# A change to a kernel

A Trainium2 kernel in raw Bass. Each change is traced through the code before it is run; then its result is given, and at the end why.

## The inputs

From the reference program:

~~~python
kernel_name = 'mk_prb_d4_jaxref_r8_578ae8'
~~~

The reference program's inputs, by name, type and shape:

~~~text
L0_attn_x: float32 [8, 512, 128]
L0_attn_Wq: float32 [128, 128]
L0_attn_bq: float32 [128]
L0_attn_Wk: float32 [128, 128]
L0_attn_bk: float32 [128]
L0_attn_Wv: float32 [128, 128]
L0_attn_bv: float32 [128]
L0_attn_temperature: float32 [16, 1, 1]
L0_ffn_w_gate: int32 [384, 128]
L0_ffn_w_up: int32 [384, 128]
L0_ffn_w_down: int32 [128, 384]
L1_attn_Wq: float32 [128, 128]
L1_attn_bq: float32 [128]
L1_attn_Wk: float32 [128, 128]
L1_attn_bk: float32 [128]
L1_attn_Wv: float32 [128, 128]
L1_attn_bv: float32 [128]
L1_attn_Wo: float32 [128, 128]
L1_attn_bo: float32 [128]
L1_ffn_r1_w: float32 [64, 134]
L1_ffn_r1_b: float32 [64]
L1_ffn_r2_w: float32 [32, 64]
L1_ffn_w_up: float32 [32, 512, 128]
L1_ffn_w_down: float32 [32, 128, 256]
L1_ffn_a_up: float32 [16, 256, 128]
L1_ffn_a_down: float32 [16, 128, 128]
L2_attn_Wq: float32 [128, 128]
L2_attn_Wk: float32 [128, 128]
L2_attn_Wv: float32 [128, 128]
L2_attn_Wm1: float32 [32, 128]
L2_attn_bm1: float32 [32]
L2_attn_Wm2: float32 [16, 32]
L2_attn_bm2: float32 [16]
L2_attn_Wproj: float32 [128, 128]
L2_attn_Wfc: float32 [512, 128]
L2_attn_Wcp: float32 [128, 512]
L2_ffn_w_g: float32 [8, 128]
L2_ffn_c_fc: float32 [8, 128, 512]
L2_ffn_c_proj: float32 [8, 512, 128]
L3_attn_Wq: float32 [128, 128]
L3_attn_Wk: float32 [128, 128]
L3_attn_Wv: float32 [128, 128]
L3_attn_Wb: float32 [128, 4]
L3_attn_conv_q_w: float32 [128, 4]
L3_attn_conv_k_w: float32 [128, 4]
L3_attn_conv_v_w: float32 [128, 4]
L3_attn_ms_w3: float32 [128, 3]
L3_attn_ms_w15: float32 [128, 15]
L3_attn_ms_w31: float32 [128, 31]
L3_attn_kernel_mix_w: float32 [96, 32]
L3_attn_channel_mixer_w: float32 [128, 128]
L3_attn_fusion_w1: float32 [140, 256]
L3_attn_fusion_b1: float32 [256]
L3_attn_fusion_w2: float32 [256, 12]
L3_attn_fusion_b2: float32 [12]
L3_attn_o_norm_w: float32 [32]
L3_attn_Wo: float32 [128, 128]
L3_ffn_v_first: float32 [4, 256, 128]
L3_ffn_capital_shares: float32 [3]
L3_ffn_ln1_w: float32 [128]
L3_ffn_ln1_b: float32 [128]
L3_ffn_ln2_w: float32 [128]
L3_ffn_ln2_b: float32 [128]
L3_ffn_Wr: float32 [128, 128]
L3_ffn_Wv: float32 [128, 128]
L3_ffn_Wo: float32 [128, 128]
L3_ffn_Ws: float32 [128, 128]
L3_ffn_K_rwkv: float32 [2, 128, 512]
L3_ffn_V_rwkv: float32 [2, 512, 128]
L3_ffn_conf_rwkv: float32 [2, 128]
L3_ffn_W1: float32 [128, 128]
L3_ffn_W2: float32 [128, 128]
L3_ffn_W3: float32 [128, 128]
L3_ffn_conf_trans: float32 [128]
L3_ffn_w_diff: float32 [128]
L3_ffn_W_aff: float32 [128, 3]
L3_ffn_W_bridge: float32 [128, 128]
~~~

## The kernel

This version passes the check below. Parts that the changes do not touch are left out, as marked.

~~~python
import itertools
from contextlib import ExitStack
import numpy as np
import concourse.bass as bass
from concourse import mybir
F32 = mybir.dt.float32
I32 = mybir.dt.int32
U32 = mybir.dt.uint32
BF16 = mybir.dt.bfloat16
ALU = mybir.AluOpType
ACT = mybir.ActivationFunctionType
AX = mybir.AxisListType
NB, T, C = 8, 512, 128
# ... lines 14 to 18 left out
class Core:
    def __init__(self, nc, ctx):
        self.nc, self.ctx, self.sems = nc, ctx, []
    def sb(self, name, shape, dt=F32):
        return self.ctx.enter_context(self.nc.sbuf_tensor(name, shape, dt))
    def ps(self, name, shape, dt=F32):
        return self.ctx.enter_context(self.nc.psum_tensor(name, shape, dt))
    def sem(self, name):
        self.sems.append(self.nc.alloc_semaphore(name))
        return self.sems[-1]
# ... lines 29 to 37 left out
def layer_norm(nc, g, tag, src, dst, dst_T, scale=1.0, bias=None, by_row=False, ahead=None):
    ctx = ExitStack()
    with ctx:
# ... lines 41 to 43 left out
        ps = k.ps(f"ln{tag}_ps", [128, 3, T])
        var_ready, std_ready, rstd_ready, xn_ready, last_ready, turned, copied = (g.sem(f"ln{tag}_{n}") for n in (
# ... lines 46 to 50 left out
        with nc.Block() as block:
# ... lines 52 to 72 left out
            def _(a):
                a.wait_ge(var_ready, 1)
                a.activation(std[:], var[:], ACT.Sqrt).then_inc(std_ready, 1)
                for b in range(NB):
                    a.wait_ge(turned, b + 1)
# ... lines 78 to 81 left out
            def _(pe):
                for b in range(NB):
# ... lines 84 to 90 left out
                    m.then_inc(turned, 1)
# ... lines 92 to 110 left out
def spill_left(sp, rows, parts, sem):
    for part, t, n in LEFT_COPIES:
        sp.dma_start(rows[:, t:t + n], parts[:, part].unsqueeze(1).broadcast_to([128, n, T])).then_inc(sem, 16)
# ... lines 114 to 120 left out
def attention0(nc, g, w):
    ctx = ExitStack()
    with ctx:
# ... lines 124 to 134 left out
        with c1:
            k1 = Core(nc, c1)
# ... lines 137 to 146 left out
            with nc.Block() as block:
# ... lines 148 to 173 left out
                def _(v):
# ... lines 175 to 184 left out
                    def second(b):
# ... lines 186 to 189 left out
                        v.tensor_tensor(rest[:, s], KV[:, s], parts[:, b % NR, 0], ALU.subtract).then_inc(S["second_rest"], 1)
                    def third(b):
                        s = b % 2
                        v.wait_ge(S["second_cast"], b + 1)
                        v.tensor_tensor(rest[:, s], rest[:, s], parts[:, b % NR, 1], ALU.subtract).then_inc(S["third_rest"], 1)
# ... lines 195 to 204 left out
                def _(a):
                    def first(b):
# ... lines 207 to 209 left out
                        a.copy(parts[:, b % NR, 0], KV[:, b % 2]).then_inc(S["first_cast"], 1)
                    a.wait_ge(g.a0_loaded, 7 * 16)
                    first(0)
                    for b in range(NB):
# ... lines 214 to 218 left out
                        a.copy(parts[:, b % NR, 1], rest[:, s]).then_inc(S["second_cast"], 1)
# ... lines 220 to 232 left out
        ps_s = [k.ps(f"a0_scores{i}", [128, 2, T]) for i in range(3)]
        ps_o = [k.ps(f"a0_out{i}", [128, T]) for i in range(2)]
        S = {n: g.sem(f"a0_{n}") for n in (
            "zeroed", "scores_ready", "max_ready", "exp_ready", "scale_ready", "used", "added")}
# ... lines 237 to 247 left out
        with nc.Block() as block:
# ... lines 249 to 255 left out
            def _(v):
# ... lines 257 to 272 left out
                def add_out(b, s):
                    v.wait_ge(S["used"], b * NRD + NRD)
                    xr = g.X[:, b].rearrange("p r c -> p (r c)")
                    v.tensor_tensor(xr, xr, ps_o[s][:], ALU.add).then_inc(S["added"], 1)
# ... lines 277 to 342 left out
def ffn0(nc, g, w):
    NH = 3
    ctx = ExitStack()
    with ctx:
# ... lines 347 to 353 left out
        ps_o = [k.ps(f"f0_o{i}", [128, T]) for i in range(2)]
        S = {n: g.sem(f"f0_{n}") for n in ("weights", "gu", "sig", "h", "out", "added")}
        with nc.Block() as block:
            @block.vector
            def _(v):
# ... lines 359 to 365 left out
                def add(b):
                    v.wait_ge(S["out"], b + 1)
                    xb = g.X[:, b].rearrange("p r c -> p (r c)")
                    v.tensor_tensor(xb, xb, ps_o[b % 2][:], ALU.add).then_inc(S["added"], 1)
# ... lines 370 to 416 left out
def project1(nc, g, weights, weights_loaded, rows_q, rows_k, v_rows, scatter):
    c1 = ExitStack()
    with c1:
        k1 = Core(nc, c1)
# ... lines 421 to 425 left out
        ps_r = [k1.ps(f"a1_proj{i}", [128, 2, T]) for i in range(2)]
        ps_v = [k1.ps(f"a1_proj_v{i}", [128, T]) for i in range(2)]
        S = {n: g.sem(f"a1p_{n}") for n in ("projected", "rot_read", "v_done", "v_read",
                                            "parts_ready")}
# ... lines 430 to 487 left out
def attention_rows1(nc, k, w, rows_q, rows_k, v_rows):
    KR = HD * TERMS
    A = {"bo": k.sb("a1_bo", [128, C]), "Wo": k.sb("a1_Wo", [128, 2, C]), "pickZ": k.sb("a1_pickZ", [128, 16]),
         "Qh": k.sb("a1_Qh", [128, 2, 8, T], BF16), "Kh": k.sb("a1_Kh", [128, 2, 8, T], BF16),
         "Vb": k.sb("a1_V", [128, 2, R, C]),
         "loaded": nc.alloc_semaphore("a1_loaded"), "ones": nc.alloc_semaphore("a1_ones"),
         "v_loaded": [nc.alloc_semaphore(f"a1_v_loaded{s}") for s in range(2)],
         "rows": [[nc.alloc_semaphore(f"a1_rows{s}{hf}") for hf in range(2)] for s in range(2)]}
# ... lines 496 to 503 left out
    def ahead(sp):
        load(sp, 0, 0, 0)
        load(sp, 0, 0, 1)
        for x in range(2):
            for n in range(3):
                p = 64 * x + KR + n
                sp.dma_start(A["Kh"][p:p + 1].rearrange("o s p t -> o (s p) t"), w["ones_row"]).then_inc(A["ones"], 16)
        load_v(sp, 0, 0)
        sp.dma_start(A["bo"][:], w["L1_attn_bo"].unsqueeze(0).broadcast_to([128, C])).then_inc(A["loaded"], 16)
        sp.dma_start(A["Wo"][:], w["L1_Wo"]).then_inc(A["loaded"], 16)
        sp.dma_start(A["pickZ"][:], w["L1_pickZ"]).then_inc(A["loaded"], 16)
        load(sp, 1, 1, 0)
    A["load"], A["load_v"], A["ahead"] = load, load_v, ahead
    return A
def attend1(nc, g, A, gather):
# ... lines 519 to 525 left out
    with ctx:
# ... lines 527 to 540 left out
        ps_s = [k.ps(f"a1_scores{i}", [128, T]) for i in range(2)]
        ps_o = k.ps("a1_out", [128, T])
        ps_p = k.ps("a1_proj", [128, T])
        S = {n: g.sem(f"a1_{n}") for n in (
            "v_ready", "first_scores", "max_ready", "max_turned", "max_copied",
            "max_split", "max_spilled", "max_moved", "scores_ready", "exp_ready", "used", "oz_copied", "z_turned",
            "rz_ready", "rz_wide", "spread", "out_ready", "y_ready", "y_read", "bo_added")}
# ... lines 548 to 559 left out
        with nc.Block() as block:
# ... lines 561 to 706 left out
            def _(a):
                def copy_max(m, first=False):
# ... lines 709 to 711 left out
                    a.copy(maxT[:], ps_p[0:NM, 0:128]).then_inc(S["max_copied"], 1)
                def copy_out(m, hf):
                    a.wait_ge(S["used"], (m + 1) * NRD)
                    a.copy(OZ[:, hf], ps_o[:]).then_inc(S["oz_copied"], 1)
# ... lines 716 to 871 left out
def turn_rows(nc, g, tag, src, dst, E):
    ctx = ExitStack()
    with ctx:
        k = Core(nc, ctx)
        ps = [k.ps(f"{tag}_turned{i}", [E, T]) for i in range(3)]
        turned, read_a, read_v = (g.sem(f"{tag}_{n}") for n in ("turned", "read_a", "read_v"))
        def spread(b):
            return (dst[:, b].rearrange("e (p r) -> e r p", r=R), ps[b % 3][:].rearrange("e (r p) -> e r p", r=R))
        with nc.Block() as block:
            @block.tensor
            def _(pe):
                for b in range(NB):
# ... lines 884 to 887 left out
                    m.then_inc(turned, 1)
            @block.scalar
            def _(a):
                for b in range(0, NB, 2):
                    a.wait_ge(turned, b + 1)
                    out, in_ = spread(b)
                    a.copy(out, in_).then_inc(read_a, 1)
            @block.vector
            def _(v):
                for b in range(1, NB, 2):
                    v.wait_ge(turned, b + 1)
                    out, in_ = spread(b)
                    v.tensor_copy(out, in_).then_inc(read_v, 1)
def route1(nc, g, w, tops, idx_put, idx_get, ahead):
# ... lines 902 to 905 left out
    with ctx:
        k = Core(nc, ctx)
        NT = NB * R
# ... lines 909 to 917 left out
        with c1:
            k1 = Core(nc, c1)
# ... lines 920 to 929 left out
            S = {n: g.sem(f"f1_{n}") for n in ("loaded", "abs_ready", "sums", "roots", "stats_ready", "turned", "stT_ready",
# ... lines 931 to 933 left out
            with nc.Block() as block:
# ... lines 935 to 969 left out
                def _(a):
                    def features(b):
                        a.wait_ge(S["turned"], b + 1)
                        if b >= 2:
                            a.wait_ge(S["h_done"], b - 1)
                        a.copy(stT[:, b % 2], ps_t[b % 2][:]).then_inc(S["stT_ready"], 1)
# ... lines 976 to 994 left out
                def _(pe):
                    def turn(b):
# ... lines 997 to 1002 left out
                        m.then_inc(S["turned"], 1)
# ... lines 1004 to 1029 left out
        with c2:
# ... lines 1031 to 1034 left out
            with nc.Block() as block:
                @block.vector
                def _(v):
                    v.tensor_reduce(q[:], P[:], AX.X, ALU.max)
                    v.drain()
                    v.tensor_tensor(P[:], P[:], bc(q[:], SH), ALU.subtract).then_inc(sub, 1)
# ... lines 1041 to 1066 left out
        with c3:
            k3 = Core(nc, c3)
            NQ = 4
            LQ = NTOK // NQ
            ST = k3.sb("f1_ST", [NE, NB, T])
            turn_rows(nc, g, "f1_score", P[:].rearrange("p (b r) e -> p b r e", r=R), ST, NE)
            SQ, eqm, pre, D = (k3.sb(f"f1_{n}", [128, LQ]) for n in ("SQ", "eqm", "pre", "D"))
# ... lines 1074 to 1078 left out
            ps_c = k3.ps("f1_ps_c", [128, 4])
# ... lines 1080 to 1082 left out
            with nc.Block() as block:
# ... lines 1084 to 1091 left out
                def _(v):
# ... lines 1093 to 1130 left out
                    v.scalar_tensor_tensor(D[:], pre[:], off[:], D[:], ALU.add, ALU.mult).then_inc(S["D_ready"], 1)
# ... lines 1132 to 1144 left out
                def _(pe):
                    pe.wait_ge(S["spread"], 7 * 16)
                    with pe.Fori(0, 30) as i:
                        pe.wait_ge(S["count_ready"], i + 1)
                        pe.matmul(ps_c[:, 0:1], fold[:], cnt[:], start=True, stop=True).then_inc(S["folded"], 1)
# ... lines 1150 to 1160 left out
def experts1(nc, g, w, ahead):
# ... lines 1162 to 1165 left out
    with ctx:
# ... lines 1167 to 1180 left out
        S = {n: g.sem(f"f1e_{n}") for n in ("x_turned", "xT_ready", "gu_done", "sg_ready", "h_ready", "y_done", "y_ready")}
        loaded = [g.sem(f"f1e_loaded{i}") for i in range(NL)]
        adapter = [g.sem(f"f1e_adapter{i}") for i in range(NL // 2)]
        stored = [g.sem(f"f1e_stored{i}") for i in range(NL)]
        with nc.Block() as block:
# ... lines 1186 to 1244 left out
            def _(v):
                def turned(e):
# ... lines 1247 to 1267 left out
            def _(a):
                def out(e):
# ... lines 1270 to 1272 left out
                    a.copy(ye[:, e % NL].rearrange("p h c -> p (h c)"), ps_y[0:HALF, e % 2, 0:2 * C]).then_inc(S["y_ready"], 1)
# ... lines 1274 to 1290 left out
def layer1(nc, g, w):
    ctx = ExitStack()
    with ctx:
# ... lines 1294 to 1300 left out
        weights_loaded = nc.alloc_semaphore("a1_weights_loaded")
# ... lines 1302 to 1324 left out
def route2(nc, g, w, tops, idx_put, idx_get, mix):
    NE, CAP = 8, int(1.25 * NTOK * 2 / 8)
    NT = NB * R
    KE = 2 * NE
    ctx = ExitStack()
    with ctx:
# ... lines 1331 to 1338 left out
        with c1:
            k1 = Core(nc, c1)
            eq, rest = k1.sb("f2_eq", [128, NT, NE]), k1.sb("f2_rest", [128, NT, NE])
            ps_l = [k1.ps(f"f2_ps_l{i}", [128, NT // 2, NE]) for i in range(2)]
            S = {n: g.sem(f"f2_{n}") for n in ("loaded", "mix_loaded", "logits", "gap_ready", "exp_ready")}
            with nc.Block() as block:
# ... lines 1345 to 1351 left out
                def _(v):
# ... lines 1353 to 1358 left out
                    v.tensor_tensor(q[:], tops[1][:], tops[0][:], ALU.subtract).then_inc(S["gap_ready"], 1)
# ... lines 1360 to 1382 left out
        with c3:
# ... lines 1384 to 1393 left out
            ps_c = k3.ps("f2_ps_c", [KE, 1])
            S = {n: g.sem(f"f2p_{n}") for n in ("loaded", "total_ready", "off_ready", "D_ready", "D_turned",
                                                "hid_done", "hid_ready", "made", "taken")}
            flat = HT[:].rearrange("e b t -> e (b t)")
            with nc.Block() as block:
# ... lines 1399 to 1445 left out
                def _(pe):
# ... lines 1447 to 1470 left out
                    pe.matmul(ps_c[:], after[:], total[:], start=True, stop=True).then_inc(S["off_ready"], 1)
# ... lines 1472 to 1499 left out
        S = {n: g.sem(f"f2e_{n}") for n in ("x_turned", "xT_ready", "h_done", "r_ready", "h_ready",
                                            "y_done", "y_ready", "free")}
# ... lines 1502 to 1603 left out
def scan2(nc, g, mix, yT, scatter):
    ORDER = (0, 2, 4, 6, 1, 3, 5, 7)
    NT = len(ORDER)
    ctx = ExitStack()
    with ctx:
# ... lines 1609 to 1611 left out
        state = k.sb("a2_state", [128, NT, T])
# ... lines 1613 to 1617 left out
        S = {n: g.sem(f"a2_{n}") for n in ("gated", "expanded", "k_read", "kv_done", "scanned", "state_ready", "picked",
                                           "y_read")}
        with nc.Block() as block:
            @block.tensor
            def _(pe):
                def expand(b, n):
# ... lines 1624 to 1628 left out
                    if i >= 2:
                        pe.wait_ge(S["kv_done"], i - 1)
                        pe.wait_ge(S["scanned"], i - 1)
                        pe.wait_ge(S["state_ready"], i - 1)
# ... lines 1633 to 1637 left out
                def add_up(b, half):
                    pe.wait_ge(S["state_ready"], b * NT + half * 4 + 4)
# ... lines 1640 to 1655 left out
            def _(a):
                def copy(i):
                    a.wait_ge(S["expanded"], i + 1)
                    if i >= 2:
                        a.wait_ge(S["kv_done"], i - 1)
                    a.copy(gk_e[:, i % 2], ps_k[:]).then_inc(S["k_read"], 1)
# ... lines 1662 to 1672 left out
            def _(v):
# ... lines 1674 to 1678 left out
                def run(b, n):
# ... lines 1680 to 1685 left out
                    v.tensor_tensor(state[:, n], state[:, n], ps_q[i % 2][:], ALU.mult).then_inc(S["state_ready"], 1)
# ... lines 1687 to 1699 left out
def finish2(nc, g, weights, weights_loaded, yT, gather):
# ... lines 1701 to 1704 left out
    with ctx:
# ... lines 1706 to 1716 left out
        S = {n: g.sem(f"a2m_{n}") for n in ("y_done", "p_done", "p_read", "sq_ready", "y_added", "f_done",
                                            "f_read", "h_ready", "m_done", "m_added")}
        got = [g.sem(f"f2_got{b}") for b in range(NB)]
        with nc.Block() as block:
# ... lines 1721 to 1770 left out
            def _(a):
                def taken(b):
# ... lines 1773 to 1775 left out
                    a.copy(ypT[:, b % 2], ps_p[:]).then_inc(S["p_read"], 1)
# ... lines 1777 to 1826 left out
def layer2(nc, g, w):
    ctx = ExitStack()
    with ctx:
# ... lines 1830 to 1855 left out
        weights_loaded = nc.alloc_semaphore("a2_weights_loaded")
# ... lines 1857 to 1862 left out
def ffn3(nc, g, w):
    NT = NB * R
    NF = 4
    ctx = ExitStack()
    with ctx:
# ... lines 1868 to 1873 left out
        weights_loaded = nc.alloc_semaphore("f3_weights_loaded")
        mix_loaded = nc.alloc_semaphore("f3_mix_loaded")
        c1 = ExitStack()
        with c1:
            k1 = Core(nc, c1)
            rows = k1.sb("f3_rows", [128, NB, R, C])
            km = Core(nc, ExitStack())
            W = km.sb("f3_W", [C, 5, C])
# ... lines 1882 to 1886 left out
            layer_norm(nc, g, "3a", g.XN, rows, HT, scale=ln_cols[:, 0:1], bias=ln_cols[:, 1:2], by_row=True,
                       ahead=load_weights)
            Ws2 = km.sb("f3_Ws2", [C, C])
            rg, pr = km.sb("f3_rg", [C, 2, T]), km.sb("f3_pr", [C, 2, T])
            ps_r, ps_v, ps_s, ps_o = ([km.ps(f"f3_ps_{n}{i}", [128, T]) for i in range(2)] for n in "rvso")
            S = {n: g.sem(f"f3_{n}") for n in ("w_done", "w_ready", "r_done", "v_done", "s_done", "r_ready",
                                               "sg_ready", "p_ready", "o_done", "o_read")}
            with nc.Block() as block:
                @block.tensor
                def _(pe):
                    def inputs(b):
# ... lines 1898 to 1901 left out
                        pe.matmul(ps_r[i][:], W[:, 0], x, start=True, stop=True).then_inc(S["r_done"], 1)
                        pe.matmul(ps_v[i][:], W[:, 1], x, start=True, stop=True).then_inc(S["v_done"], 1)
                        pe.matmul(ps_s[i][:], Ws2[:], x, start=True, stop=True).then_inc(S["s_done"], 1)
                    def outputs(b):
                        pe.wait_ge(S["p_ready"], b + 1)
                        if b >= 2:
                            pe.wait_ge(S["o_read"], b - 1)
# ... lines 1909 to 1913 left out
                    pe.matmul(ps_o[0][:, 0:C], W[:, 3], W[:, 4], start=True, stop=True).then_inc(S["w_done"], 1)
# ... lines 1915 to 1921 left out
                def _(a):
                    for b in range(NB):
# ... lines 1924 to 1927 left out
                        a.activation(rg[:, i], ps_r[i][:], ACT.Sigmoid).then_inc(S["r_ready"], 1)
                        a.wait_ge(S["s_done"], b + 1)
                        a.activation(SG[:, b], ps_s[i][:], ACT.Sigmoid).then_inc(S["sg_ready"], 1)
                @block.vector
                def _(v):
# ... lines 1933 to 1939 left out
                    def add(b):
                        v.wait_ge(S["o_done"], b + 1)
                        v.tensor_tensor(g.XN[:, b], g.XN[:, b], ps_o[b % 2][:].rearrange("p (r c) -> p r c", r=R), ALU.add
                                        ).then_inc(S["o_read"], 1)
# ... lines 1944 to 1946 left out
                    v.wait_ge(S["w_done"], 1)
                    v.tensor_copy(Ws2[:], ps_o[0][:, 0:C]).then_inc(S["w_ready"], 1)
# ... lines 1949 to 1956 left out
def experts3(nc, g, weights, weights_loaded, SG, HT):
# ... lines 1958 to 1960 left out
    with ctx:
# ... lines 1962 to 1973 left out
        S = {n: g.sem(f"f3e_{n}") for n in ("bids_done", "conf_ready", "bids_read", "h_done", "g_ready", "relu_ready", "h_ready",
                                            "y_done", "yT_ready", "turned", "added")}
        with nc.Block() as block:
            @block.tensor
            def _(pe):
# ... lines 1979 to 2012 left out
                def turn(b, e):
# ... lines 2014 to 2020 left out
                    m.then_inc(S["turned"], 1)
# ... lines 2022 to 2039 left out
            def _(a):
# ... lines 2041 to 2050 left out
                def evict(b, e):
                    j = 3 * b + e
                    a.wait_ge(S["y_done"], j + 1)
                    if j >= 2:
                        a.wait_ge(S["turned"], j - 1)
                    a.copy(yT[:, j % 2], ps_y[j % 2][:]).then_inc(S["yT_ready"], 1)
# ... lines 2057 to 2067 left out
            def _(v):
# ... lines 2069 to 2076 left out
                def winners(b):
# ... lines 2078 to 2095 left out
                    v.tensor_tensor(w_, w_, top[:].unsqueeze(2).broadcast_to([128, R, 3]), ALU.is_equal)
# ... lines 2097 to 2100 left out
                def add(b, e):
                    j = 3 * b + e
                    v.wait_ge(S["turned"], j + 1)
# ... lines 2104 to 2121 left out
def attention3(nc, g, w):
    k = Core(nc, ExitStack())
    NC3 = T // 32
    with k.ctx:
        VT = k.sb("a3_VT", [C, NB, PAD3 + T])
        MS = k.sb("a3_MS", [C, NB, T])
        spill = {n: nc.dram_tensor(f"a3_spill_{n}", (NB, 128, m * T), F32, kind="Internal").ap()
                 for n, m in (("q", 1), ("ka", 2), ("vk", 2))}
        taps = k.sb("a3_taps", [C, 3 + 15 + 31])
        MK2 = k.sb("a3_MK2", [C, C])
# ... lines 2132 to 2137 stand in the diff
            kw = Core(nc, ExitStack())
            consts = [kw.sb("a3_W", [C, 4, C]), kw.sb("a3_cwr", [128, 3, 4, C]), kw.sb("a3_MKT", [C, 3, C]),
                      kw.sb("a3_CM", [C, C]), taps, kw.sb("a3_hm8", [128, 2, 8]), kw.sb("a3_sp8", [8, 2, 128]),
                      kw.sb("a3_low", [128, 32]), kw.sb("a3_incl", [128, 32])]
            consts_loaded = nc.alloc_semaphore("a3_consts_loaded")
            def load_consts(sp):
                for t, src in zip(consts, (w["L3_Wqkvb"], w["L3_cwr"].unsqueeze(0).broadcast_to([128, 3, 4, C]), w["L3_MKT"],
                                           w["L3_attn_channel_mixer_w"], w["L3_taps"], w["L3_hm8"], w["L3_sp8"],
                                           w["L3_low"], w["L3_incl32"])):
                    sp.dma_start(t[:], src).then_inc(consts_loaded, 16)
# ... lines 2148 to 2157 stand in the diff
EARLY3 = 5
def tap_sum(v, VT, taps, D, b, s):
    x, tap = VT[:, b, PAD3 - s:PAD3 - s + T], taps[:, 18 + MS3 - 1 - s:18 + MS3 - s]
# ... lines 2161 to 2166 stand in the diff
    with ctx:
        k = Core(nc, ctx)
        W, cwr, MKT, CM, taps, hm8, sp8, low, incl = consts
        We = k.sb("a3_We", [C, 3, 4, C])
        MK = k.sb("a3_MK", [C, 3, C])
        small = k.sb("a3_small", [8, 1])
        sg, y, sq = k.sb("a3_sg", [C, 3, T]), k.sb("a3_y", [C, 2, 2, T]), k.sb("a3_sq", [C, 2, T])
        beta, kb, vb = (k.sb(f"a3_{n}", [C, T]) for n in ("beta", "kb", "vb"))
        nrm, rs = k.sb("a3_nrm", [8, T]), k.sb("a3_rs", [8, T])
        ka, vk = k.sb("a3_ka", [C, 2, 2, T]), k.sb("a3_vk", [C, 2, 2, T])
# ... lines 2177 to 2181 left out
        S = {n: g.sem(f"a3a_{n}") for n in (
            "mk_done", "mk_read", "we_ready", "proj_done", "beta_done", "beta_ready", "sig_ready", "y_ready", "sq_ready",
            "sums_done", "roots_ready", "rs_ready", "spread_done", "normed", "kb_ready", "hc_ready", "quads_done",
            "masked")}
        spilled = [g.sem(f"a3a_spilled{i}") for i in range(2)]
        NSP = 7 * 16
        NLD = 9 * 16
        with nc.Block() as block:
            @block.sync
            def _(sp):
                def spill_chunks(b):
                    s = b % 2
                    sp.wait_ge(S["masked"], b + 1)
                    sp.dma_start(spill["ka"][b], ka[:, s].rearrange("p a t -> p (a t)")).then_inc(spilled[s], 16)
                    for h in range(4):
                        sp.dma_start(mats[b, h].rearrange("n c e -> c n e"),
                                     A[32 * h:32 * h + 32, s].rearrange("c (n e) -> c n e", e=32)
                                     ).then_inc(spilled[s], 16)
                for b in range(NB):
# ... lines 2201 to 2204 left out
                    sp.dma_start(spill["q"][b], y[:, s, 0]).then_inc(spilled[s], 16)
                    sp.dma_start(spill["vk"][b], vk[:, s].rearrange("p a t -> p (a t)")).then_inc(spilled[s], 16)
# ... lines 2207 to 2210 left out
            def _(pe):
# ... lines 2212 to 2234 left out
                def quads(b):
# ... lines 2236 to 2238 left out
                    for out, left, right in ((ps_a, kb[:], y[:, s, 1]), (ps_l, y[:, s, 1], y[:, s, 0])):
                        for n in range(NC3):
                            cs = slice(32 * n, 32 * n + 32)
                            for h in range(4):
                                hs = slice(32 * h, 32 * h + 32)
                                m = pe.matmul(out[hs, cs], left[hs, cs], right[hs, cs], start=True, stop=True)
                    m.then_inc(S["quads_done"], 1)
                pe.wait_ge(consts_loaded, NLD)
# ... lines 2247 to 2291 left out
            def _(v):
# ... lines 2293 to 2308 left out
                def tap(n, s):
                    col = OFF[n] + SIZE[n] - 1 - s
                    if n == 2:
                        v.tensor_scalar(G[:, s], MK[:, n], taps[:, col:col + 1], None, ALU.mult)
                    else:
                        v.scalar_tensor_tensor(G[:, s], MK[:, n], taps[:, col:col + 1], G[:, s], ALU.mult, ALU.add)
                v.memset(VT[:, :, 0:PAD3], 0.0)
                v.memset(small[:], 1e-6)
                v.wait_ge(consts_loaded, NLD)
                for n in range(3):
                    m = v.tensor_tensor(We[:, n], cwr[:, n], W[:, n].unsqueeze(1).broadcast_to([C, 4, C]), ALU.mult)
# ... lines 2320 to 2325 left out
                v.tensor_copy(MK2[:], MK[:, 2])
                for b in range(NB):
# ... lines 2328 to 2343 left out
                    v.tensor_tensor(vb[:], VT[:, b, PAD3:PAD3 + T], beta[:], ALU.mult)
                    v.wait_ge(S["spread_done"], b + 1)
                    v.tensor_tensor(y[:, s], y[:, s], ps_n[:], ALU.mult).then_inc(S["normed"], 1)
                    v.drain()
                    v.tensor_tensor(kb[:], y[:, s, 1], beta[:], ALU.mult).then_inc(S["kb_ready"], 1)
                    v.transpose(vk[:, s, 0], vb[:])
                    v.transpose(ka[:, s, 0], y[:, s, 1])
                    v.drain()
# ... lines 2352 to 2358 stand in the diff
    with ctx:
        k = Core(nc, ctx)
        M = k.sb("a3_M", [128, NG, CH, CH])
        MT = k.sb("a3_MT", [128, NG, CH, CH])
        prod = k.sb("a3_prod", [128, NG * (CH // 2) * (CH // 2)])
        ps_m = [k.ps(f"a3_ps_m{i}", [C, T]) for i in range(2)]
        S = {n: g.sem(f"a3b_{n}") for n in ("loaded", "solved", "stored", "ms_done", "ms_read")}
        with nc.Block() as block:
            @block.sync
            def _(sp):
# ... lines 2369 to 2374 stand in the diff
                                 MT[:, t].rearrange("p e c -> p (e c)")).then_inc(S["stored"], 16)
                sp.wait_ge(S["stored"], NG * 16)
            @block.vector
            def _(v):
                for b in range(NB):
                    tap_sum(v, VT, taps, D, b, MIXED3)
                v.wait_ge(S["loaded"], NG * 16)
                for j in range(1, CH - 1):
                    n = CH - 1 - j
                    pv = prod[:, 0:NG * n * j].rearrange("p (t i e) -> p t i e", i=n, e=j)
                    v.tensor_tensor(pv, M[:, :, j + 1:CH, j].unsqueeze(3).broadcast_to([128, NG, n, j]),
                                    M[:, :, j, 0:j].unsqueeze(2).broadcast_to([128, NG, n, j]), ALU.mult)
# ... lines 2387 to 2393 left out
                for s in range(MIXED3 + 1, MIXED3 + EARLY3):
                    for b in range(NB):
                        tap_sum(v, VT, taps, D, b, s)
                    v.drain()
            @block.tensor
            def _(pe):
                for b in range(NB):
                    if b >= 2:
                        pe.wait_ge(S["ms_read"], b - 1)
                    for s in range(MIXED3):
                        m = pe.matmul(ps_m[b % 2][:], G[:, s], VT[:, b, PAD3 - s:PAD3 - s + T], start=(s == 0),
                                      stop=(s == MIXED3 - 1))
                    m.then_inc(S["ms_done"], 1)
            @block.scalar
            def _(a):
# ... lines 2409 to 2425 stand in the diff
        with c1:
            k1 = Core(nc, c1)
# ... lines 2428 to 2459 stand in the diff
                            cs = slice(256 * p + 32 * n, 256 * p + 32 * n + 32)
                            for hs in heads:
                                m = pe.matmul(ps_u[p][hs, n], invT[hs, s, 8 * p + n], vk[hs, s, :, cs], start=True,
                                              stop=True)
# ... lines 2464 to 2470 stand in the diff
                            pe.wait_ge(S["o_read"], i - 1)
                        for n in range(8):
                            cs = slice(256 * p + 32 * n, 256 * p + 32 * n + 32)
                            for hs in heads:
                                pe.matmul(ps_w[p][hs, n], uw[hs, p, n, 32:64], ka[hs, s, :, cs], start=True, stop=True)
# ... lines 2476 to 2486 stand in the diff
                        a.wait_ge(S["u_done"], i + 1)
                        if i >= 2:
                            a.wait_ge(S["w_done"], i - 1)
                        a.copy(uw[:, i % 2], ps_u[i % 2][:]).then_inc(S["u_read"], 1)
                    solved(0)
                    for i in range(NHB):
# ... lines 2493 to 2573 stand in the diff
        k = Core(nc, ctx)
        W1x, W1f = k.sb("a3f_W1x", [C, 256]), k.sb("a3f_W1f", [12, 256])
        b1 = k.sb("a3f_b1", [128, 2])
        W2, b2 = k.sb("a3f_W2", [128, 2, 12]), k.sb("a3f_b2", [128, 12])
        nw, Wo = k.sb("a3f_nw", [C, 1]), k.sb("a3f_Wo", [C, C])
        eps = k.sb("a3f_eps", [128, 1])
        br = k.sb("a3f_br", [128, 2, 3, T])
# ... lines 2581 to 2592 left out
        ps_o, ps_y = k.ps("a3f_ps_o", [C, T]), k.ps("a3f_ps_y", [128, T])
        S = {n: g.sem(f"a3d_{n}") for n in (
            "loaded", "wo_ready", "turned", "br_ready", "F_ready", "F_turned", "FT_ready", "h_done", "h_ready", "l_done",
            "l_read", "diff_ready", "exp_ready", "o_ready", "sq_ready", "ss_ready", "root_ready", "on_ready", "o_turned", "oT_ready",
            "y_done", "y_read")}
        NLD = 7 * 16
        def heads(x):
            return x.rearrange("p (m d) -> p m d", d=32)
        def by_row(x):
            return x.rearrange("c (p r) -> c r p", r=R)
        with nc.Block() as block:
            @block.sync
            def _(sp):
                for t, src in ((W1x, w["L3_W1x"]), (W1f, w["L3_W1f"]), (b1, w["L3_b1"]), (W2, w["L3_W2"]),
                               (b2, w["L3_attn_fusion_b2"].unsqueeze(0).broadcast_to([128, 12])), (nw, w["L3_nw"]),
                               (Wo, w["L3_attn_Wo"])):
                    sp.dma_start(t[:], src).then_inc(S["loaded"], 16)
            @block.tensor
            def _(pe):
                def turn(b):
                    for n, x in enumerate((MS[:, b], OT[:, b], VT[:, b, PAD3:PAD3 + T])):
                        i = 3 * b + n
                        if i >= 2:
# ... lines 2616 to 2626 stand in the diff
                        pe.wait_ge(S["h_ready"], b)
                    for c in range(2):
                        pe.matmul(ps_h[:, c].rearrange("f (r p) -> f r p", r=R), W1x[:, c * 128:(c + 1) * 128],
                                  by_row(g.XT[:, b]), start=True, stop=False)
                def turn_features(b):
                    pe.wait_ge(S["F_ready"], b + 1)
                    if b:
                        pe.wait_ge(S["FT_ready"], b)
                    for r in range(R):
                        m = pe.transpose(ps_f[:, r * 128:(r + 1) * 128], F[:, r].rearrange("p n h -> p (n h)"), g.ident[:])
# ... lines 2637 to 2651 left out
                def turn_out(b):
# ... lines 2653 to 2655 left out
                    for r in range(R):
                        m = pe.transpose(ps_o[:, r * 128:(r + 1) * 128], o[:, r * 128:(r + 1) * 128], g.ident[:])
                    m.then_inc(S["o_turned"], 1)
# ... lines 2659 to 2666 left out
                pe.wait_ge(S["loaded"], NLD)
# ... lines 2668 to 2687 left out
            def _(a):
                def branches(b):
                    if b >= 2:
                        a.wait_ge(S["o_ready"], b - 1)
                    for n in range(3):
                        i = 3 * b + n
                        a.wait_ge(S["turned"], i + 1)
                        a.copy(br[:, b % 2, n], ps_t[i % 2][:]).then_inc(S["br_ready"], 1)
# ... lines 2696 to 2707 left out
                def out_turned(b):
                    a.wait_ge(S["o_turned"], b + 1)
                    if b:
                        a.wait_ge(S["y_done"], b)
                    a.copy(oT[:], ps_o[:]).then_inc(S["oT_ready"], 1)
                a.wait_ge(S["loaded"], NLD)
# ... lines 2714 to 2735 left out
            def _(v):
# ... lines 2737 to 2749 left out
                v.wait_ge(S["loaded"], NLD)
                v.tensor_scalar(Wo[:], Wo[:], nw[:], None, ALU.mult).then_inc(S["wo_ready"], 1)
                features(0)
                for b in range(NB):
# ... lines 2754 to 2756 left out
                    v.tensor_tensor(lg[:].rearrange("p (r h) n -> p r (h n)", r=R),
                                    ps_l[:].rearrange("p (r h) n -> p r (h n)", r=R),
                                    b2[:].unsqueeze(1).broadcast_to([128, R, 12]), ALU.add).then_inc(S["l_read"], 1)
# ... lines 2760 to 2775 left out
                    if b:
                        v.wait_ge(S["o_turned"], b)
# ... lines 2778 to 2793 left out
def build(nc, w, out):
    ctx = ExitStack()
    with ctx:
# ... lines 2797 to 2800 left out
        g.ident = g.sb("ident", [128, 128])
# ... lines 2802 to 2808 left out
        g.a0_loaded = nc.alloc_semaphore("a0_loaded")
        g.f0_weights = [g.sb(f"f0_wi{n}", [C, 3 * 128], I32) for n in range(3)]
        g.f0_loaded = nc.alloc_semaphore("f0_loaded")
        g.ln_cols = g.sb("f3_ln_cols", [C, 4])
        zeroed = g.sem("zeroed")
        g.slots_zeroed = nc.alloc_semaphore("slots_zeroed")
        until_l2 = ctx.enter_context(ExitStack())
        zeros = Core(nc, until_l2).sb("zeros", [128, 1280])
        loaded = g.sem("loaded")
        x_loaded = [g.sem(f"x_loaded{i}") for i in range(4)]
        x_rows = "b (p r) c -> p b (r c)"
        with nc.Block() as block:
# ... lines 2821 to 2827 left out
            def _(sp):
                for i in range(4):
                    bs = slice(2 * i, 2 * i + 2)
                    sp.dma_start(g.X[:, bs].rearrange("p b r c -> p b (r c)"),
                                 w["L0_attn_x"][bs].rearrange(x_rows, r=R)).then_inc(x_loaded[i], 16)
                sp.dma_start(g.ident[:], w["identity"]).then_inc(loaded, 16)
# ... lines 2834 to 2875 left out
def layout(inputs):
# ... lines 2877 to 2901 left out
    turned = [(np.arange(C) - 32 * n) % C for n in range(4)]
# ... lines 2903 to 2978 left out
~~~

## The check

Each version is built for the chip and then run in the instruction-level simulator with its race detector on. The run must end, and the outputs must be finite and agree with the reference within bounds. A version can fail by a data race, a semaphore race, a deadlock, NaN or inf, wrong values, a read of memory that it has not written, or a refusal by the build. The simulator fills memory that was never written with NaN and refuses most reads of bytes that still belong to an earlier tile. The race detector takes semaphore waits and drains, with what follows from them, as order. Queue order serves between TensorE's matmuls and transposes, except in the row-tile case below; on another engine it does not order a compute instruction's write after an earlier compute instruction's read, whatever the distance. It also counts as data races, when nothing orders them, two engines on one PSUM bank and 32-partition quadrant, reads included; two matmuls from different row tiles of one tiling mode into one bank and quadrant; and two Pool instructions in which different Q7 cores both read or both write the same 16 partitions, the cores being counted from each operand's start partition. A wait on an engine's compute instruction covers its earlier compute instructions. Most reads of SBUF or PSUM bytes last written under another tensor's name are refused, padding included.

## Change 1, to the kernel above

~~~diff
--- before.py
+++ after.py
@@ -2132,6 +2132,11 @@
         D = k.sb("a3_D", [C, NB, T])
         mats = nc.dram_tensor("a3_mats", (NB, 4, NC3, 32, 32), F32, kind="Internal").ap()
         invs = nc.dram_tensor("a3_invs", (NB, 4, NC3, 32, 32), F32, kind="Internal").ap()
+        ring = [k.sb(f"a3_{n}", [128, RING3, 2, T]) for n in ("lka", "lvk")]
+        ring_loaded = nc.alloc_semaphore("a3_ring_loaded")
+        def load_ring(sp):
+            for b in range(RING3):
+                load_chunks3(sp, spill, ring, b, ring_loaded)
         cg = ExitStack()
         with cg:
             G = Core(nc, cg).sb("a3_G", [C, MIXED3, C])
@@ -2148,10 +2153,11 @@
             layer_norm(nc, g, "3", g.X, g.XN, g.XT, ahead=load_consts)
             chunk_inputs3(nc, g, consts, consts_loaded, VT, G, MK2, spill, mats)
             kw.ctx.close()
-            solve_and_convolve3(nc, g, VT, G, taps, MS, D, mats, invs)
+            solve_and_convolve3(nc, g, VT, G, taps, MS, D, mats, invs, load_ring)
         OT = k.sb("a3_OT", [C, NB, T])
-        chunk_scan3(nc, g, w, OT, spill, invs, VT, taps, D)
-        fusion3(nc, g, w, VT, MS, D, MK2, OT)
+        chunk_scan3(nc, g, w, OT, spill, invs, VT, taps, D, MS, MK2, ring, ring_loaded)
+        fusion3(nc, g, w, VT, MS, OT)
+RING3 = 3
 MS3 = 31
 PAD3 = MS3 - 1
 MIXED3 = 15
@@ -2161,6 +2167,11 @@
     if s == MIXED3:
         return v.tensor_scalar(D[:, b], x, tap, None, ALU.mult)
     return v.scalar_tensor_tensor(D[:, b], x, tap, D[:, b], ALU.mult, ALU.add)
+def load_chunks3(sp, spill, ring, b, sem):
+    ka, vk = ring
+    s = b % RING3
+    sp.dma_start(vk[:, s].rearrange("p a t -> p (a t)"), spill["vk"][b]).then_inc(sem, 16)
+    sp.dma_start(ka[:, s].rearrange("p a t -> p (a t)"), spill["ka"][b]).then_inc(sem, 16)
 def chunk_inputs3(nc, g, consts, consts_loaded, VT, G, MK2, spill, mats):
     NC3 = T // 32
     ctx = ExitStack()
@@ -2352,7 +2363,7 @@
                     v.transpose(vk[:, s, 1], kb[:]).then_inc(S["hc_ready"], 1)
                     v.drain()
                 masks(NB - 1)
-def solve_and_convolve3(nc, g, VT, G, taps, MS, D, mats, invs):
+def solve_and_convolve3(nc, g, VT, G, taps, MS, D, mats, invs, ahead):
     NG = NB * 4 * (T // 32) // 128
     CH = 32
     ctx = ExitStack()
@@ -2369,6 +2380,7 @@
                 for t in range(NG):
                     sp.dma_start(M[:, t].rearrange("p c e -> p (c e)"),
                                  mats.rearrange("(t b) h n c e -> t (b h n) (c e)", b=2)[t]).then_inc(S["loaded"], 16)
+                ahead(sp)
                 for t in range(NG):
                     sp.wait_ge(S["solved"], t + 1)
                     sp.dma_start(invs.rearrange("(t b) h n e c -> t (b h n) (e c)", b=2)[t],
@@ -2409,17 +2421,19 @@
                 for b in range(NB):
                     a.wait_ge(S["ms_done"], b + 1)
                     a.copy(MS[:, b], ps_m[b % 2][:]).then_inc(S["ms_read"], 1)
-def chunk_scan3(nc, g, w, OT, spill, invs, VT, taps, D):
+def chunk_scan3(nc, g, w, OT, spill, invs, VT, taps, D, MS, MK2, ring, ring_loaded):
     NC3 = T // 32
     NHB = 2 * NB
     ctx = ExitStack()
     with ctx:
         k = Core(nc, ctx)
-        AT, QW, BN = (k.sb(f"a3_{n}", [128, NB, NC3, 32]) for n in ("AT", "QW", "BN"))
-        q, invT = k.sb("a3_lq", [128, 2, T]), k.sb("a3_linvT", [128, 2, NC3, 32])
-        ka, vk = k.sb("a3_lka", [128, 2, 2, T]), k.sb("a3_lvk", [128, 2, 2, T])
+        AQ = k.sb("a3_AQ", [128, NB, 2, NC3, 32])
+        BT = k.sb("a3_BT", [128, NB, NC3, 32])
+        ka, vk = ring
+        invT = k.sb("a3_linvT", [128, RING3, NC3, 32])
         uw = k.sb("a3_uw", [128, 2, 8, 64])
         St = k.sb("a3_state", [128, 2, NB, 32])
+        turned = k.sb("a3_turned", [128, NB, 32])
         eye = k.sb("a3_eye", [128, 32])
         OTn = OT[:].rearrange("p b (n c) -> p b n c", c=32)
         c1 = ExitStack()
@@ -2428,32 +2442,37 @@
             ps_u = [k1.ps(f"a3_ps_u{i}", [128, 8, 64]) for i in range(2)]
             ps_w = [k1.ps(f"a3_ps_w{i}", [128, 8, 64]) for i in range(2)]
             ps_o = [k1.ps(f"a3_ps_o{i}", [128, 8, 64]) for i in range(2)]
-            S = {n: g.sem(f"a3c_{n}") for n in ("const", "u_done", "u_read", "w_done", "w_read", "o_turned", "o_read")}
-            loaded = [g.sem(f"a3c_loaded{i}") for i in range(2)]
-            NLD = 7 * 16
+            ps_c = [k1.ps(f"a3_ps_c{i}", [C, T]) for i in range(2)]
+            S = {n: g.sem(f"a3c_{n}") for n in ("const", "u_done", "u_read", "w_done", "w_read", "o_read", "tapped",
+                                                "conv_done", "q_loaded", "conv_read")}
+            inv_loaded = [g.sem(f"a3c_inv_loaded{i}") for i in range(RING3)]
+            loaded = [g.sem(f"a3c_loaded{i}") for i in range(RING3)]
             with nc.Block() as block:
                 @block.sync
                 def _(sp):
-                    sp.dma_start(eye[:], w["L3_eye32"]).then_inc(S["const"], 16)
                     for b in range(NB):
-                        s = b % 2
-                        if b >= 2:
-                            sp.wait_ge(S["w_done"], 2 * b - 2)
-                            sp.wait_ge(S["w_read"], 2 * b - 2)
-                        sp.dma_start(vk[:, s].rearrange("p a t -> p (a t)"), spill["vk"][b]).then_inc(loaded[s], 16)
+                        s = b % RING3
+                        if b >= RING3:
+                            sp.wait_ge(S["w_done"], 2 * (b - RING3) + 2)
+                            sp.wait_ge(S["w_read"], 2 * (b - RING3) + 2)
                         for h in range(4):
                             sp.dma_start(invT[32 * h:32 * h + 32, s], invs[b, h].rearrange("n e c -> e n c")
-                                         ).then_inc(loaded[s], 16)
-                        sp.dma_start(ka[:, s].rearrange("p a t -> p (a t)"), spill["ka"][b]).then_inc(loaded[s], 16)
-                        sp.dma_start(q[:, s], spill["q"][b]).then_inc(loaded[s], 16)
+                                         ).then_inc(inv_loaded[s], 16)
+                        if b == 0:
+                            sp.dma_start(eye[:], w["L3_eye32"]).then_inc(S["const"], 16)
+                        sp.dma_start(AQ[:, b, 1].rearrange("p n c -> p (n c)"), spill["q"][b]).then_inc(S["q_loaded"], 16)
+                        if b >= RING3:
+                            load_chunks3(sp, spill, ring, b, loaded[s])
                 @block.tensor
                 def _(pe):
                     heads = [slice(32 * h, 32 * h + 32) for h in range(4)]
                     def solve(i):
                         b, p = divmod(i, 2)
-                        s = b % 2
+                        s = b % RING3
                         if p == 0:
-                            pe.wait_ge(loaded[s], (b // 2 + 1) * NLD)
+                            pe.wait_ge(inv_loaded[s], (b // RING3 + 1) * 4 * 16)
+                            if b >= RING3:
+                                pe.wait_ge(loaded[s], b // RING3 * 2 * 16)
                         if i >= 2:
                             pe.wait_ge(S["u_read"], i - 1)
                         for n in range(8):
@@ -2464,7 +2483,7 @@
                         m.then_inc(S["u_done"], 1)
                     def step_matrices(i):
                         b, p = divmod(i, 2)
-                        s = b % 2
+                        s = b % RING3
                         pe.wait_ge(S["u_read"], i + 1)
                         if i >= 2:
                             pe.wait_ge(S["w_read"], i - 1)
@@ -2476,11 +2495,19 @@
                             for hs in heads:
                                 m = pe.matmul(ps_o[p][hs, n], uw[hs, p, n, 0:32], ka[hs, s, :, cs], start=True, stop=True)
                         m.then_inc(S["w_done"], 1)
+                    def convolve(b):
+                        pe.wait_ge(S["tapped"], b + 1)
+                        if b >= 2:
+                            pe.wait_ge(S["conv_read"], b - 1)
+                        pe.matmul(ps_c[b % 2][:], MK2[:], D[:, b], start=True, stop=True).then_inc(S["conv_done"], 1)
+                    pe.wait_ge(ring_loaded, RING3 * 2 * 16)
                     solve(0)
                     for i in range(NHB):
                         if i + 1 < NHB:
                             solve(i + 1)
                         step_matrices(i)
+                        if i >= 5 and i % 4 in (1, 2):
+                            convolve((i - 5) // 4 * 2 + i % 4 - 1)
                 @block.scalar
                 def _(a):
                     def solved(i):
@@ -2493,81 +2520,86 @@
                         b, p = divmod(i, 2)
                         if i + 1 < NHB:
                             solved(i + 1)
-                        a.wait_ge(S["o_turned"], i + 1)
+                        a.wait_ge(S["w_done"], i + 1)
+                        a.copy(BT[:, b, 8 * p:8 * p + 8], ps_o[p][:, :, 0:32])
                         a.copy(OTn[:, b, 8 * p:8 * p + 8], ps_o[p][:, :, 32:64]).then_inc(S["o_read"], 1)
                 @block.vector
                 def _(v):
-                    late = [(s, b) for s in range(MIXED3 + EARLY3, MS3) for b in range(NB)]
+                    late = [(s, b) for j in range(0, NB, 2) for s in range(MIXED3 + EARLY3, MS3) for b in (j, j + 1)]
                     v.wait_ge(S["const"], 16)
                     for i in range(NHB):
                         b, p = divmod(i, 2)
+                        for s, c in late[len(late) * i // NHB:len(late) * (i + 1) // NHB]:
+                            if c % 2 == 0:
+                                v.drain()
+                            m = tap_sum(v, VT, taps, D, c, s)
+                            if s == MS3 - 1:
+                                m.then_inc(S["tapped"], 1)
                         v.wait_ge(S["w_done"], i + 1)
-                        v.transpose(BN[:, b, 8 * p:8 * p + 8], ps_o[p][:, :, 0:32]).then_inc(S["o_turned"], 1)
-                        v.tensor_tensor(AT[:, b, 8 * p:8 * p + 8], eye[:].unsqueeze(1).broadcast_to([128, 8, 32]),
+                        ns = slice(8 * p, 8 * p + 8)
+                        v.tensor_tensor(AQ[:, b, 0, ns], eye[:].unsqueeze(1).broadcast_to([128, 8, 32]),
                                         ps_w[p][:, :, 0:32], ALU.subtract)
-                        v.tensor_tensor(QW[:, b, 8 * p:8 * p + 8],
-                                        q[:, b % 2, 256 * p:256 * p + 256].rearrange("p (n c) -> p n c", c=32),
-                                        ps_w[p][:, :, 32:64], ALU.subtract).then_inc(S["w_read"], 1)
-                        for s, c in late[len(late) * i // NHB:len(late) * (i + 1) // NHB]:
-                            if c == 0:
-                                v.drain()
-                            tap_sum(v, VT, taps, D, c, s)
+                        if p == 0:
+                            v.wait_ge(S["q_loaded"], NB * 16 if b >= NB - RING3 else (b + RING3) * 16)
+                        v.tensor_tensor(AQ[:, b, 1, ns], AQ[:, b, 1, ns], ps_w[p][:, :, 32:64], ALU.subtract
+                                        ).then_inc(S["w_read"], 1)
+                        if i >= 6 and i % 4 in (2, 3):
+                            c = (i - 6) // 4 * 2 + i % 4 - 2
+                            v.wait_ge(S["conv_done"], c + 1)
+                            v.tensor_tensor(MS[:, c], MS[:, c], ps_c[c % 2][:], ALU.add).then_inc(S["conv_read"], 1)
                         if p:
                             pair_statistics(v, g, g.XN, b)
-        ps_s = [k.ps(f"a3_ps_s{i}", [128, 2, 4, 32]) for i in range(2)]
-        ps_r = [k.ps(f"a3_ps_r{i}", [128, NB, 32]) for i in range(2)]
-        S = {n: g.sem(f"a3s_{n}") for n in ("out_done", "out_read")}
+        ps_s = [k.ps(f"a3_ps_s{i}", [128, 2, 8, 64]) for i in range(2)]
+        ps_c = [k.ps(f"a3_ps_d{i}", [C, T]) for i in range(2)]
+        S = {n: g.sem(f"a3s_{n}") for n in ("out_read", "conv_done")}
         moved = [g.sem(f"a3s_moved{i}") for i in range(2)]
         state_ready = [g.sem(f"a3s_state_ready{i}") for i in range(2)]
+        LATE = {4: NB - 2, 6: NB - 1}
         with nc.Block() as block:
             @block.tensor
             def _(pe):
-                def state(n, b):
-                    return BN[:, b, 0] if n == 1 else St[:, n % 2, b]
                 def move(n, f):
-                    if n >= 2:
-                        pe.wait_ge(state_ready[f], n - 1)
-                    for b in range(4 * f, 4 * f + 4):
-                        for h in range(4):
-                            hs = slice(32 * h, 32 * h + 32)
-                            m = pe.matmul(ps_s[f][hs, n % 2, b - 4 * f], AT[hs, b, n], state(n, b)[hs], start=True,
-                                          stop=True)
-                    m.then_inc(moved[f], 1)
-                def read(n, f):
-                    if n == NC3 - 1:
-                        pe.wait_ge(state_ready[f], n - 1)
+                    pe.wait_ge(state_ready[f], n)
                     if f == 0 and n >= 3:
                         pe.wait_ge(S["out_read"], n - 2)
                     for b in range(4 * f, 4 * f + 4):
                         for h in range(4):
                             hs = slice(32 * h, 32 * h + 32)
-                            m = pe.matmul(ps_r[n % 2][hs, b], state(n, b)[hs], QW[hs, b, n], start=True, stop=True)
-                    if f:
-                        m.then_inc(S["out_done"], 1)
+                            m = pe.matmul(ps_s[n % 2][hs, f, b % 4], St[hs, n % 2, b], AQ[hs, b, :, n], start=True, stop=True)
+                    m.then_inc(moved[f], 1)
                 for n in range(1, NC3):
-                    if n < NC3 - 1:
-                        move(n, 0)
-                        move(n, 1)
-                    read(n, 0)
-                    read(n, 1)
+                    move(n, 0)
+                    move(n, 1)
+                    if n in LATE:
+                        b = LATE[n]
+                        pe.matmul(ps_c[b % 2][:], MK2[:], D[:, b], start=True, stop=True).then_inc(S["conv_done"], 1)
             @block.vector
             def _(v):
                 def advance(n, f):
                     bs = slice(4 * f, 4 * f + 4)
                     v.wait_ge(moved[f], n)
-                    if n >= 3:
-                        v.wait_ge(S["out_done"], n - 1)
-                    v.tensor_tensor(St[:, (n + 1) % 2, bs], BN[:, bs, n], ps_s[f][:, n % 2], ALU.add
-                                    ).then_inc(state_ready[f], 1)
+                    v.tensor_tensor(turned[:, bs], BT[:, bs, n], ps_s[n % 2][:, f, 0:4, 0:32], ALU.add)
+                    v.drain()
+                    v.transpose(St[:, (n + 1) % 2, bs], turned[:, bs]).then_inc(state_ready[f], 1)
                 def output(n):
-                    v.wait_ge(S["out_done"], n)
-                    v.tensor_tensor(OTn[:, :, n], OTn[:, :, n], ps_r[n % 2][:], ALU.add).then_inc(S["out_read"], 1)
+                    o = OTn[:, :, n].rearrange("p (f b) c -> p f b c", f=2)
+                    v.tensor_tensor(o, o, ps_s[n % 2][:, :, 0:4, 32:64], ALU.add).then_inc(S["out_read"], 1)
+                for f in range(2):
+                    bs = slice(4 * f, 4 * f + 4)
+                    v.transpose(St[:, 1, bs], BT[:, bs, 0]).then_inc(state_ready[f], 1)
                 for n in range(1, NC3):
                     if n < NC3 - 1:
                         advance(n, 0)
                         advance(n, 1)
+                    else:
+                        v.wait_ge(moved[0], n)
+                        v.wait_ge(moved[1], n)
                     output(n)
-def fusion3(nc, g, w, VT, MS, D, MK2, OT):
+                    if n - 1 in LATE:
+                        b = LATE[n - 1]
+                        v.wait_ge(S["conv_done"], b - NB + 3)
+                        v.tensor_tensor(MS[:, b], MS[:, b], ps_c[b % 2][:], ALU.add)
+def fusion3(nc, g, w, VT, MS, OT):
     NH = 4 * R
     ctx = ExitStack()
     with ctx:
@@ -2616,11 +2648,7 @@
                             pe.wait_ge(S["br_ready"], i - 1)
                         for r in range(R):
                             out = ps_t[i % 2][:, r * 128:(r + 1) * 128]
-                            if n == 0:
-                                pe.matmul(out, by_row(x)[:, r], g.ident[:], start=True, stop=False)
-                                m = pe.matmul(out, by_row(D[:, b])[:, r], MK2[:], start=False, stop=True)
-                            else:
-                                m = pe.transpose(out, by_row(x)[:, r], g.ident[:])
+                            m = pe.transpose(out, by_row(x)[:, r], g.ident[:])
                         m.then_inc(S["turned"], 1)
                 def hidden_x(b):
                     if b:
~~~

### Trace

1. The diff, hunk by hunk.
- `attention3`: new SBUF `ring` (`a3_lka`, `a3_lvk`, [128, 3, 2, T]), semaphore `ring_loaded`, `load_ring`; `RING3 = 3`.
- `load_chunks3`: two DMAs of `spill["vk"][b]`, `spill["ka"][b]` into slot `b % 3`.
- `solve_and_convolve3`: `ahead(sp)` after the `M` loads.
- `chunk_scan3` allocation: `AQ`, `BT`, `turned` replace `AT`, `QW`, `BN`, `q`; `invT` gets 3 slots; PSUM `ps_c`; semaphores `tapped`, `conv_done`, `q_loaded`, `conv_read`, `inv_loaded[3]`, `loaded[3]`.
- Sync queue: ring of 3, q loaded straight into `AQ[:, b, 1]` on `q_loaded`.
- TensorE: new waits in `solve`, new `convolve`.
- ScalarE: copies `BT` and `OTn` out of `ps_o` after `w_done`.
- VectorE: taps reordered, `AQ` updates, `MS += ps_c`.
- Second block: `move` and `read` merged into one matmul to `ps_s` [128, 2, 8, 64]; two late convolutions.
- `fusion3`: branch 0 becomes a plain transpose of `MS`.

2. Ring prefetch. `load_ring` reads the spills written in the earlier block of `chunk_inputs3`; the final wait on `spilled` lies in left-out lines. It issues 3 × 2 DMAs, 96 counts, and `pe.wait_ge(ring_loaded, RING3 * 2 * 16)` asks for the full 96 before `solve(0)`. Only all six DMAs meet that value.

3. PSUM space. Block one: `ps_u`, `ps_w`, `ps_o` are 8 × 64 × 4 = 2048 bytes each, six banks, plus two `ps_c` of 512 × 4 bytes: eight banks of eight. Block two: `ps_s` is 2 × 8 × 64 × 4 = 4096 bytes, two banks each, plus two `ps_c`: six. The SBUF total cannot be formed, since `g` allocations are left out; the ring adds 24 KiB per partition during `layer_norm` and `chunk_inputs3`, an open build risk.

4. `inv_loaded[s]` and `loaded[s]`. Slot 0 serves b = 0, 3, 6. `solve` waits `inv_loaded` 64, 128, 192. Can the loads of b = 3 fill the count for b = 0? They follow `sp.wait_ge(S["w_done"], 2)`, which follows `solve(0)` and its wait. For b = 7: `w_done` ≥ 10 covers batch 4, slot 1. `loaded[s]` waits are 32 for b = 3 to 5 and 64 for b = 6, 7, matching two DMAs per refill. `w_done` comes from the last matmul of `step_matrices`, covering the earlier readers of `ka`, `vk`, `invT`. Slot reuse is ordered.

5. `q_loaded`. Eight DMAs, one per b, share this semaphore, 16 each. The sync queue issues q0, q1, q2 ungated; q(b) for b ≥ 3 follows `w_done` and `w_read` ≥ 2(b − 3) + 2. VectorE waits at i = 2b for `NB * 16 if b >= NB - RING3 else (b + RING3) * 16`: 48, 64, 80, 96, 112, 128, 128, 128.
- b = 0: 48. q3 needs `w_read` ≥ 2, which VectorE gives at i = 1, after this wait. Only q0 to q2 can contribute.
- b = 1 (i = 2): 64. q3 needs `w_read` ≥ 2, given. q4 needs `w_read` ≥ 4, given at i = 3, after the wait. So 64 means q0 to q3 complete.
- b = 4 (i = 8): 112, q0 to q6; q6 needs `w_read` ≥ 8, given at i = 7; q7 needs 10, given at i = 9.
- b = 5 (i = 10): 128; q7 needs 10, available.
The Trainium skill, "DMA: Bandwidth & Descriptors", warns that a later DMA can fill a shared count; here each value equals all DMAs that can have been issued. No cycle either: the gating `w_done` values precede the same step.

6. `tapped`. `late` has 4 pairs × 11 taps (s = 20 to 30) × 2 = 88 entries; step i takes 88i // 16 to 88(i+1) // 16. Pair j ends in step 4j + 3 (entries 16 to 21 for j = 0), with batch order c, c + 1, so `tapped` counts batches in order. Successive updates of `D[:, c]` are two entries apart, and a drain precedes every even c: even-to-even and odd-to-odd both have a drain between.

7. `convolve` schedule. i = 5, 6, 9, 10, 13, 14 give b = 0, 1, 2, 3, 4, 5. `convolve(0)` follows `step_matrices(5)` and needs `tapped` ≥ 1, from VectorE step 3, which of TensorE's counts needs only `w_done` ≥ 3. `convolve(2)` at i = 9 needs `tapped` ≥ 3 (step 7) and `conv_read` ≥ 1. VectorE adds at i = 6, 7, 10, 11, 14, 15 for c = 0 to 5; c = 0 at step 6 needs `w_done` ≥ 7 and `conv_done` ≥ 1, both issued earlier on TensorE. c = 5 at step 15 needs `conv_done` ≥ 6, from i = 14. `convolve(5)` needs `conv_read` ≥ 4, step 11. The counts meet without a cycle.

8. Bank sharing in block one. `ps_o[p]` is now read by ScalarE alone after `w_done` ≥ i + 1, `ps_w[p]` by VectorE alone; TensorE rewrites them after `w_read` and `o_read` ≥ i − 1. The `o_read` increment on the second copy covers the `BT` copy. The removed `o_turned` only separated two readers of `ps_o`.

9. Block two, TensorE. `move(n, f)` writes `ps_s[n % 2][hs, f, b % 4]`, [32, 64], from `St` [32, 32] and `AQ[hs, b, :, n]` [32, 2, 32]; index f spans 2048 bytes, one bank. Each row tile h writes its own quadrant, so no two row tiles share bank and quadrant. `state_ready[f]` is 1 after the opening transpose and n + 1 after `advance(n)`; the wait for n fits. Overwrite of `ps_s[n % 2]`: `out_read` ≥ n − 2 before f = 0, and f = 1 follows in TensorE queue order. While `advance(n, 0)` reads bank f = 0, TensorE writes bank f = 1.

10. Block two, VectorE. `advance(n, f)` writes `turned[:, bs]`, drains, and transposes it. Is the next write of `turned[:, bs]` ordered after that read? It follows `v.wait_ge(moved[f], n + 1)`, and that `move` waited `state_ready[f]` ≥ n + 1 from the transpose itself. `St[:, (n+1) % 2]` was last read by `move(n − 1)`, covered by `moved[f]` ≥ n. `output(n)` follows both `moved` waits, for n = 15 through the else branch, and reads only written columns 0:4, 32:64. `St[:, 1]` is first written by the opening transpose.

11. Late convolutions. n = 4 gives b = 6, n = 6 gives b = 7, on separate banks; VectorE waits `conv_done` ≥ 1 at n = 5 and ≥ 2 at n = 7. `D[:, 6:8]` was finished in the previous block.

12. Values. With X = uw_uᵀ·ka0, the old state was S₁ = Xᵀ, S' = ATᵀS + BN. New: `BT` = X, psum = Sᵀ·AT, so transposing BT + SᵀAT per 32 × 32 block gives BN + ATᵀS. The output SᵀQW is unchanged. Fusion formerly formed MSᵀ + DᵀMK2; now MS gains MK2ᵀD for all eight batches and its transpose equals the same sum.

13. Weighing. No step reached a certain fault. The riskiest new access is the read of `AQ[:, b, 1]` behind the shared `q_loaded`, closed by `sp.wait_ge(S["w_read"], 2 * (b - RING3) + 2)` holding each later q load until after the wait. The unsummed SBUF growth remains the chief possible failure. The version is expected to pass.

Verdict before the run: it passes the check (chance of passing: 70 in 100).

### Result

The version passed the check. It also gave the right result on a Trainium2 chip.

## Why change 1 passed

A near version failed with a data race:

~~~text
PsumBankConflict: PSUM bank conflict (core 0): DVE READ(a3_ps_s1) and the earlier PE WRITE(a3_ps_s1) both use PSUM bank 1, partitions 0-31, and nothing orders them: the earlier instruction is PE instruction #7856 and engine DVE is only synchronized with PE instructions through #7843.
Prior Instruction I-18333 :  PE Matmult out=[dt.float32@a3_ps_s1_set+448:[[512, 32], [1, 64]]] in=[dt.float32@a3_AQ_set+7200:[[8192, 32], [512, 2], [1, 32]], dt.float32@a3_state_set+480:[[512, 32], [1, 32]]] start_tensor_calc=True stop_tensor_calc=True tile_size=(32, 32) tile_position=(0, 0) 
[cut]
~~~

From that version to this one:

~~~diff
--- before.py
+++ after.py
@@ -2550,5 +2550,5 @@
                         if p:
                             pair_statistics(v, g, g.XN, b)
-        ps_s = [k.ps(f"a3_ps_s{i}", [128, NB, 64]) for i in range(2)]
+        ps_s = [k.ps(f"a3_ps_s{i}", [128, 2, 8, 64]) for i in range(2)]
         ps_c = [k.ps(f"a3_ps_d{i}", [C, T]) for i in range(2)]
         S = {n: g.sem(f"a3s_{n}") for n in ("out_read", "conv_done")}
@@ -2566,5 +2566,5 @@
                         for h in range(4):
                             hs = slice(32 * h, 32 * h + 32)
-                            m = pe.matmul(ps_s[n % 2][hs, b], St[hs, n % 2, b], AQ[hs, b, :, n], start=True, stop=True)
+                            m = pe.matmul(ps_s[n % 2][hs, f, b % 4], St[hs, n % 2, b], AQ[hs, b, :, n], start=True, stop=True)
                     m.then_inc(moved[f], 1)
                 for n in range(1, NC3):
@@ -2579,10 +2579,10 @@
                     bs = slice(4 * f, 4 * f + 4)
                     v.wait_ge(moved[f], n)
-                    v.tensor_tensor(turned[:, bs], BT[:, bs, n], ps_s[n % 2][:, bs, 0:32], ALU.add)
+                    v.tensor_tensor(turned[:, bs], BT[:, bs, n], ps_s[n % 2][:, f, 0:4, 0:32], ALU.add)
                     v.drain()
                     v.transpose(St[:, (n + 1) % 2, bs], turned[:, bs]).then_inc(state_ready[f], 1)
                 def output(n):
-                    v.tensor_tensor(OTn[:, :, n], OTn[:, :, n], ps_s[n % 2][:, :, 32:64], ALU.add
-                                    ).then_inc(S["out_read"], 1)
+                    o = OTn[:, :, n].rearrange("p (f b) c -> p f b c", f=2)
+                    v.tensor_tensor(o, o, ps_s[n % 2][:, :, 0:4, 32:64], ALU.add).then_inc(S["out_read"], 1)
                 for f in range(2):
                     bs = slice(4 * f, 4 * f + 4)
~~~

In the second block of `chunk_scan3`, VectorE reads half f = 0 while TensorE may still be writing half f = 1: `advance(n, 0)` waits only on `v.wait_ge(moved[f], n)`, and `move(n, 1)` comes after that increment. The Trainium skill, "PSUM — Partial Sum Buffer", states that two engines on one bank and 32-partition quadrant collide even at different addresses; the check counts that as a data race.

The shape `[128, 2, 8, 64]` keeps them apart. Each f spans 8 × 64 × 4 = 2048 bytes, so `ps_s[n % 2][hs, f, b % 4]` and the read `[:, f, 0:4, 0:32]` share a bank only within one f, where `moved[f]` orders them.

The near version's `[128, NB, 64]` is 2048 bytes in all: one bank for both halves. Its message names a DVE read of `a3_ps_s1` against the matmul at `a3_ps_s1_set+448` = 7 × 64, so b = 7, and `a3_AQ_set+7200` = 7 × 1024 + 32, so n = 1. That write belongs to `move(1, 1)`, partitions 0-31. DVE was synchronized through #7843 only, the writer being #7856; the reader's line is cut, but the add in `advance(1, 0)` is the only DVE read of `a3_ps_s1` that does not come after a wait on `moved[1]`.

In the original kernel `ps_s[f]` was one tensor per half, and `ps_r` was read after `out_done`, incremented only for f = 1.

The trace in hindsight. The forecast was right. Step 9 decided it: "index f spans 2048 bytes, one bank", and VectorE on bank f = 0 while TensorE writes bank f = 1. Step 13 ranked `q_loaded` riskiest; the near version failed on this bank split instead.

Step 3's "the ring adds 24 KiB" holds on recount: the two tensors total 2 × 3 × 2 × 512 × 4 = 24576 bytes. Step 8 is false in "only separated two readers of `ps_o`": `o_turned` was also ScalarE's only wait there, so it carried the order of its copy after the matmuls, which `a.wait_ge(S["w_done"], i + 1)` now gives directly.

Step 2 rested on left-out lines for the final `spilled` wait, and step 3 left the SBUF total unsummed. The pass settles both, and the shared `q_loaded` counts of step 5; the chip run gave right values.

To carry over. When a change merges per-half PSUM tensors into one while each half keeps its own semaphore, compute the bytes each half spans per partition and check that the half being read lies in a different 2 KiB bank from the half TensorE may still be writing on the same quadrant.
